# A change to a kernel

A Trainium2 kernel in raw Bass. Each change is traced through the code before it is run; then its result is given, and at the end why.

## The inputs

The reference program's inputs, by name, type and shape:

~~~text
L0_attn_x: float32 [8, 256, 128]
L0_attn_Wq: float32 [128, 128]
L0_attn_Wk: float32 [128, 128]
L0_attn_Wv: float32 [128, 128]
L0_attn_Wo: float32 [128, 128]
L0_attn_lq1: float32 [8]
L0_attn_lk1: float32 [8]
L0_attn_lq2: float32 [8]
L0_attn_lk2: float32 [8]
L0_ffn_Wr: float32 [128, 8]
L0_ffn_br: float32 [8]
L0_ffn_W1: float32 [8, 128, 512]
L0_ffn_b1: float32 [8, 512]
L0_ffn_g1: float32 [8, 512]
L0_ffn_be1: float32 [8, 512]
L0_ffn_W2: float32 [8, 512, 128]
L0_ffn_b2: float32 [8, 128]
L0_ffn_g2: float32 [8, 128]
L0_ffn_be2: float32 [8, 128]
~~~

## The kernel

This version passes the check below. Parts that the changes do not touch are left out, as marked.

~~~python
from contextlib import ExitStack
import math
import concourse.bass as bass
from concourse import mybir
F32 = mybir.dt.float32
BF16 = mybir.dt.bfloat16
I32 = mybir.dt.int32
U32 = mybir.dt.uint32
ALU = mybir.AluOpType
ACT = mybir.ActivationFunctionType
X = mybir.AxisListType.X
P = 128
BATCH, SEQ, DIM = 8, 256, 128
TOK = BATCH * SEQ
TT = TOK // P
# ... lines 16 to 21 stand in the diff
VD = DIM // HEADS
SLOTS, MAXSLOT = 8, 6
LAMBDA_INIT = 0.8 - 0.6 * math.exp(-0.3 * 6)
GUARD = 2.0 ** 60
A_STEPS, B_STEPS, D_STEPS = 10, 5, 5
PACK = 8
def experts(eng, eid, n, count):
    v = eng.value_load(eid[0:1, bass.ds(n, 1)], min_val=0, max_val=NE ** PACK - 1)
    return [(v >> (3 * k)) & (NE - 1) for k in range(count)]
class Steps:
    def __init__(self, eng, sem):
        self.eng, self.sem, self.n = eng, sem, 0
    def __call__(self, ins):
        ins.then_inc(self.sem, 1)
        self.n += 1
        self.eng.wait_ge(self.sem, self.n)
class LoopSteps:
    def __init__(self, eng, sem):
        self.eng, self.sem, self.base, self.n = eng, sem, 0, 0
    def start(self, base):
        self.base, self.n = base, 0
    def __call__(self, ins):
        ins.then_inc(self.sem, 1)
        self.n += 1
        self.eng.wait_ge(self.sem, self.base + self.n)
def build(nc, x, Wq, Wk, Wv, Wo, lq1, lk1, lq2, lk2, Wr, br, W1, b1, g1, be1, W2, b2, g2, be2, out, stages=("f1", "at", "f2")):
    with ExitStack() as ctx:
        def sb(name, shape, dt=F32):
# ... lines 50 to 59 stand in the diff
        xn = sb("xn", [P, TT, DIM])
        w1s = sb("w1s", [P, NE * FF])
        w2s = sb("w2s", [P, NE, FC, DIM])
        w2c = sb("w2c", [P, NE * FC * DIM])
        wrs = sb("wrs", [P, NE])
        rows = sb("rows", [96, P])
        cols = sb("cols", [P, 96])
# ... lines 67 to 73 stand in the diff
        b1p = sb("b1p", [3, NE * FF], BF16)
        ident = sb("ident", [P, P])
        ones = sb("ones", [P, P])
        mean_w = sb("mean_w", [P, P])
        ones16 = sb("ones16", [P, P], BF16)
        before = sb("before", [P, P], BF16)
        eps_c = sb("eps_c", [P, 1])
# ... lines 81 to 88 left out
        mv = sb("mv", [P, TT, 2])
# ... lines 90 to 94 left out
        oh = sb("oh", [P, TOPK, TT, NE])
        m12 = sb("m12", [P, TOPK, TT])
        mw = sb("mw", [P, TT])
        picked = sb("picked", [P, TT, NE], BF16)
        gate = sb("gate", [P, TOPK, TT])
        gden = sb("gden", [P, TT])
# ... lines 101 to 104 left out
        tri = sb("tri", [P, NE, NE])
        rank = sb("rank", [P, TT, NE])
        posf = sb("posf", [P, TOPK * TT])
        posi = sb("posi", [P, TOPK * TT], I32)
# ... lines 109 to 115 stand in the diff
        slot_f = sb("slot_f", [P, 40])
        slot_i = sb("slot_i", [P, 40], U32)
        slot_u = sb("slot_u", [P, 40], U32)
        dest_f = sb("dest_f", [P, 40])
        dest_u = sb("dest_u", [P, 40], U32)
        ecmp = sb("ecmp", [1, 48, NE])
        eidf = sb("eidf", [1, 48])
# ... lines 123 to 142 stand in the diff
        s_ld_w = sem("s_ld_w")
        s_ld_w2 = sem("s_ld_w2")
        s_ld_w1 = sem("s_ld_w1")
        s_bc = sem("s_bc")
        s_ld_a = sem("s_ld_a")
        s_lam = sem("s_lam")
        s_const = sem("s_const")
        s_pool = sem("s_pool")
        s_dve = sem("s_dve")
        s_cols = sem("s_cols")
        s_colc = sem("s_colc")
        s_b1 = sem("s_b1")
        s_b1d = sem("s_b1d")
        s_w2g = sem("s_w2g")
        s_mean = sem("s_mean")
# ... lines 158 to 163 stand in the diff
        mask_k = sb("mask_k", [P, P], BF16)
        neg_half = sb("neg_half", [P, 32])
        wrow = sb("wrow", [P, 4, DIM])
        wqkvo = sb("wqkvo", [P, 4, DIM])
# ... lines 168 to 171 left out
        neg_lam = sb("neg_lam", [P, 1])
        ast = sb("ast", [P, 2, 6])
        amv = sb("amv", [P, 2, 2])
        ave = sb("ave", [P, 2])
# ... lines 176 to 189 stand in the diff
        mx = sb("mx", [P, 2 * SUB])
        mpart = sb("mpart", [P, 2, P], BF16)
        prob = sb("prob", [P, 2, 2, 3 * P])
        rsum = sb("rsum", [P, 2, SUB])
        ow = sb("ow", [P, 2, SUB, VD])
        od = sb("od", [P, 2, HEADS, VD])
        osq = sb("osq", [P, 2, HEADS, VD])
        oms = sb("oms", [P, 2 * HEADS])
        orr = sb("orr", [P, 2 * HEADS])
        vnew = sb("vnew", [P, 2, DIM])
        oT = sb("oT", [P, 2 * P])
# ... lines 201 to 217 stand in the diff
                    sp.wait_ge(S[f"yld{b % 2}"], b // 2 * 32)
                for k in range(TOPK):
                    sp.dma_start(yk[:, k, 2 * b:2 * b + 2, :], rows_k[:, k, 2 * b:2 * b + 2, :]).then_inc(S[f"yld{b % 2}"], 16)
            if last:
                for b in range(BATCH):
                    sp.wait_ge(S["comb"], 2 * b + 2)
                    sp.dma_start(out[b].rearrange("(u p) d -> p u d", p=P), xs[:, 2 * b:2 * b + 2, :]).then_inc(s_out, 16)
        def moe_gpsimd(pool, S):
            pool.wait_ge(S["xnst"], 16)
            pool.wait_ge(S["slot"], 1)
            def gather(n, u):
# ... lines 229 to 250 stand in the diff
                act.wait_ge(S["xnTp"], g + 1)
                if g:
                    act.wait_ge(S["lgp"], g)
# ... lines 254 to 299 stand in the diff
                pe.wait_ge(S["xn"], 4 * g + 4)
                if g >= 2:
                    pe.wait_ge(S["xnTc"], g - 1)
                for j in range(4):
                    last = pe.transpose(bank[g % 2][:, j * P:(j + 1) * P], xn[:, 4 * g + j, :], ident[:])
                last.then_inc(S["xnTp"], 1)
                pe.wait_ge(S["xnTc"], g + 1)
# ... lines 307 to 309 left out
                last.then_inc(S["lgp"], 1)
            pe.wait_ge(S["picked"], 1)
# ... lines 312 to 318 left out
            for t in range(TT):
                last = pe.matmul(bank[4][:, 0:NE], ones16[:], picked[:, t, :], start=(t == 0), stop=(t == TT - 1))
            last.then_inc(S["rankp"], 1)
            for c in range(TOPK * TT):
                if c % 8 == 0:
                    pe.wait_ge(S["oh"], c // 8 + 1)
                last = pe.matmul(bank[5][:, 0:80], oh_lo[:, c, :], oh_hi[:, c, :, :], start=(c == 0), stop=(c == TOPK * TT - 1))
            last.then_inc(S["slotp"], 1)
            pe.wait_ge(S["eid"], 1)
# ... lines 328 to 382 stand in the diff
            for t in range(TT):
                dve.bn_stats(stats[:, t, :], xs[:, t, :]).then_inc(S["lstep"], 1)
            for t in range(TT):
                dve.wait_ge(S["lstep"], t + 1)
                dve.bn_aggr(mv[:, t, :], stats[:, t, :]).then_inc(S["mv"], 1)
            dve.wait_ge(S["sd"], 1)
            step(dve.reciprocal(rstd[:], sdev[:]))
            for t in range(TT):
                dve.tensor_scalar(xn[:, t, :], xs[:, t, :], mv[:, t, 0:1], rstd[:, t:t + 1],
                                  ALU.subtract, ALU.mult).then_inc(S["xn"], 1)
            dve.wait_ge(S["lgp"], 4)
# ... lines 394 to 405 left out
            dve.tensor_tensor(picked[:], oh[:, 0], oh[:, 1], ALU.add).then_inc(S["picked"], 1)
            dve.tensor_tensor(mw[:], m12[:, 1, :], m12[:, 0, :], ALU.subtract).then_inc(S["top"], 1)
            dve.wait_ge(S["rankp"], 1)
# ... lines 409 to 423 left out
            for q in range(4):
# ... lines 425 to 431 left out
                dve.tensor_scalar(oh_hi[:, c, 1, :], oh_hi[:, c, 1, :], row_id[:], None, ALU.mult).then_inc(S["oh"], 1)
# ... lines 433 to 443 left out
            ins.then_inc(S["eid"], 1)
            dve.wait_ge(S["slotp"], 1)
            step(dve.tensor_copy(slot_t[:], bank[5][:, 40:80]))
            step(dve.scalar_tensor_tensor(slot_f[:], bank[5][:, 0:40], float(P), slot_t[:], ALU.mult, ALU.add))
            step(dve.tensor_scalar(slot_i[:], slot_f[:], float(TOK - 1), None, ALU.add))
            dve.tensor_scalar(slot_u[:], slot_i[:], TOK - 1, None, ALU.bitwise_and).then_inc(S["slot"], 1)
            step(dve.scalar_tensor_tensor(dest_f[:], slot_f[:], 0.0, spare[:], ALU.is_equal, ALU.mult))
            dve.tensor_tensor(dest_u[:], dest_f[:], slot_f[:], ALU.add).then_inc(S["dest"], 1)
# ... lines 452 to 515 stand in the diff
                for t in (2 * b, 2 * b + 1):
                    if k:
                        dve.wait_ge(S["pcomb"], t + 1)
                    dve.scalar_tensor_tensor(xs[:, t, :], yk[:, k, t, :], gate[:, k, t:t + 1], xs[:, t, :], ALU.mult, ALU.add
                                             ).then_inc(S["comb" if k else "pcomb"], 1)
        def turns(eng, turn):
            for t in range(3):
                turn(t, t % 2)
            with eng.Fori(0, (BATCH - 3) // 2) as i:
                for u in range(2):
                    turn(i * 2 + (3 + u), (3 + u) % 2)
            for t in range(BATCH - 1, BATCH + 3):
                turn(t, t % 2)
        def stages_of(t):
# ... lines 530 to 535 stand in the diff
                hold_pool(S["pcomb"], b * 2 + 1)
                pool.tensor_tensor(ysum[:], y[:, 0], y[:, 1], ALU.add).then_inc(S["pcomb"], 1)
                hold_pool(S["pcomb"], b * 2 + 2)
                x2 = xs[:, bass.ds(b * 2, 2), :]
                pool.tensor_tensor(x2, x2, ysum[:], ALU.add).then_inc(S["comb"], 1)
            def hold_pool(semaphore, n):
                pool.wait_ge(semaphore, n)
                pool.tensor_tensor(gpad[:, 1:2], eps_c[0:1, :], eps_c[0:1, :], ALU.add)
            def turn(t, par):
# ... lines 545 to 548 left out
                if D_:
                    pool.wait_ge(A["msq"], t - 2)
                    pool.tensor_tensor(orr[:], oms[:], neg_half[:, 0:2 * HEADS], ALU.pow).then_inc(A["rms"], 1)
# ... lines 552 to 555 left out
        def att_scalar(act):
# ... lines 557 to 559 left out
            act.copy(wqkvo[:, 1:3], bank[7][:, P:3 * P].rearrange("p (a b) -> p a b", a=2)).then_inc(A["wTc"], 1)
            act.wait_ge(A["lam"], 1)
            act.activation(lam_e[:], lam_s[:], ACT.Exp).then_inc(A["lame"], 1)
            def turn(t, par):
# ... lines 564 to 569 left out
                def expo(g):
                    act.wait_ge(A["st"], c * 8 + g + 1)
# ... lines 572 to 581 left out
                if C_:
                    act.wait_ge(A["mTp"], c + 1)
                    act.copy(mxT[:], bank[1][:, 0:3 * P // 2].bitcast(BF16)).then_inc(A["mTc"], 1)
# ... lines 585 to 591 left out
                if A_:
                    act.wait_ge(A["xTp"], t + 1)
                    act.copy(axT[:], bank[1][:, 0:2 * P]).then_inc(A["xTc"], 1)
# ... lines 595 to 597 left out
                if A_:
                    for u in range(2):
# ... lines 600 to 603 left out
                        act.copy(qk[:, :, u, :], o[:, 0:2 * DIM].rearrange("p (a b) -> p a b", a=2)).then_inc(A["qkv"], 1)
                        act.copy(vnew[:, u, :], o[:, 2 * DIM:3 * DIM]).then_inc(A["vc"], 1)
# ... lines 606 to 609 left out
                if D_:
                    act.wait_ge(A["oTp"], d + 1)
                    act.copy(oT[:], bank[1][:, 0:2 * P]).then_inc(A["oTc"], 1)
                if C_:
                    expo(6)
                    expo(7)
                if A_:
                    turned(kT, bank[2][:], "k", 0, t, par)
            turns(act, turn)
        def att_tensor(pe):
            pe.wait_ge(s_ld_a, 80)
            for j in range(4):
                last = pe.transpose(bank[7][:, j * P:(j + 1) * P], wrow[:, j, :], ident[:])
            last.then_inc(A["wT"], 1)
            pe.wait_ge(A["wTc"], 1)
            def turn8(src, u, dst):
                for hp in range(HEADS):
# ... lines 627 to 629 left out
            def turn(t, par):
# ... lines 631 to 664 left out
                def values(g):
# ... lines 666 to 669 left out
                    at = dict(tile_position=(0, 32 * (g % 4)))
# ... lines 671 to 738 left out
        def att_vector(dve, step):
            dve.wait_ge(s_ld_a, 80)
            step(dve.tensor_tensor(lam_p[:], lam_in[:, 0:4:2, :], lam_in[:, 1:4:2, :], ALU.mult))
            dve.tensor_reduce(lam_s[:], lam_p[:], X, ALU.add).then_inc(A["lam"], 1)
# ... lines 743 to 747 left out
            def statistics(a):
                for u in range(2):
                    dve.bn_stats(ast[:, u, :], xs[:, bass.ds(a * 2 + u, 1), :]).then_inc(A["astep"], 1)
                    a_step.n += 1
                dve.wait_ge(A["astep"], a_step.base + a_step.n)
                dve.memset(hold[:, 0:1], 0.0)
                for u in range(2):
                    dve.bn_aggr(amv[:, u, :], ast[:, u, :]).then_inc(A["astep"], 1)
                    a_step.n += 1
                dve.wait_ge(A["astep"], a_step.base + a_step.n)
                dve.tensor_scalar(ave[:], amv[:, :, 1], EPS, None, ALU.add).then_inc(A["var"], 1)
            def norm(a):
                dve.wait_ge(A["rs"], a + 1)
                for u in range(2):
# ... lines 762 to 768 stand in the diff
                    a_step(dve.tensor_scalar(qk2, qk2, GUARD, -GUARD, ALU.min, ALU.max))
                a_step(dve.tensor_copy(part[:, j], qk2))
                if j < 2:
                    a_step(dve.tensor_tensor(qk2, qk2, part[:, j], ALU.subtract))
            def pieces(a):
                if not (isinstance(a, int) and a == 0):
# ... lines 775 to 802 left out
            def weigh(d):
# ... lines 804 to 808 left out
                second = rsum[:].rearrange("p u (j s g) -> p (u j) s g", s=2, g=4)[:, :, 1, :]
# ... lines 810 to 836 left out
                    dve.wait_ge(sems["f1"]["comb"], t + 1)
# ... lines 838 to 874 left out
                    assert b_step.n == B_STEPS, b_step.n
                if D_:
                    assert d_step.n == D_STEPS, d_step.n
# ... lines 878 to 884 stand in the diff
            step(dve.tensor_tensor(b1lo[:], b1lo[:], b1hi[:, 1, :], ALU.subtract))
            dve.tensor_copy(b1hi[:, 2, :], b1lo[:]).then_inc(s_b1, 1)
            w2cv = w2c[:].rearrange("p (a c d) -> p a c d", a=NE, c=FC)
            dve.wait_ge(s_b2m, 1)
            for h in range(2):
                step(dve.tensor_copy(b2p[:, 512 * h:512 * h + 512], bank[6 + h][:]))
            dve.sem_inc(s_b2c, 1)
# ... lines 892 to 901 left out
        def weights_tensor(pe):
            pe.wait_ge(s_colc, 1)
            pe.wait_ge(s_ld_w2, 16)
            for h in range(2):
                for a in range(4):
                    e = 4 * h + a
                    o = bank[6 + h][:, a * DIM:(a + 1) * DIM]
                    for c in range(FC):
                        j = 32 + e * FC + c
# ... lines 911 to 916 stand in the diff
                for c in range(FC):
                    last = pe.matmul(bank[1 + h][:].rearrange("p (a d) -> p a d", d=DIM), mean_w[:],
                                     w2cv[:, 4 * h:4 * h + 4, c, :], start=(c == 0), stop=(c == FC - 1))
# ... lines 920 to 924 left out
        def _(sp):
            sp.dma_start(xs[:], x.rearrange("b (u p) d -> p (b u) d", p=P)).then_inc(s_ld_x, 16)
            sp.dma_start(wrs[:], Wr).then_inc(s_ld_w, 16)
            sp.dma_start(rows[0:32, :], g1.rearrange("a (c p) -> (a c) p", p=P)).then_inc(s_ld_w, 16)
            sp.dma_start(rows[32:64, :], be1.rearrange("a (c p) -> (a c) p", p=P)).then_inc(s_ld_w, 16)
# ... lines 930 to 935 stand in the diff
                sp.dma_start(wrow[:, j, :], w).then_inc(s_ld_a, 16)
            sp.wait_ge(s_b1, 1)
            for j in range(3):
                sp.dma_start(b1p[j:j + 1, :], b1hi[:, j, :]).then_inc(s_b1d, 16)
            for k in sems:
                moe_sync(sp, sems[k], k == list(sems)[-1])
            sp.wait_ge(s_out, 16 * BATCH)
        @block.gpsimd
        def _(pool):
            st = Steps(pool, s_pool)
            st(pool.memset(ones[:], 1.0))
            pool.affine_select(out=ident[:], in_=ones[:], compare_op=ALU.is_equal, fill=0.0, base=0,
                               pattern=[[-1, P]], channel_multiplier=1).then_inc(s_const, 1)
            pool.memset(mean_w[:], 1.0 / FF).then_inc(s_const, 1)
            pool.memset(eps_c[:], EPS).then_inc(s_const, 1)
            st(pool.memset(ones16[:], 1.0))
            pool.affine_select(out=before[:], in_=ones16[:], compare_op=ALU.is_gt, fill=0.0, base=0,
                               pattern=[[1, P]], channel_multiplier=-1).then_inc(s_const, 1)
            st(pool.memset(e_lt[:], 1.0))
            pool.affine_select(out=e_lt[:], in_=e_lt[:], compare_op=ALU.is_gt, fill=0.0, base=0,
                               pattern=[[1, NE], [-1, NE]], channel_multiplier=0).then_inc(s_const, 1)
            io = dict(channel_multiplier=0, allow_small_or_imprecise_dtypes=True)
            pool.iota(first_w[:], pattern=[[-1, NE]], base=NE, **io).then_inc(s_const, 1)
            pool.iota(lo_iota[:], pattern=[[1, P]], base=0, **io).then_inc(s_const, 1)
            pool.iota(tile_iota[:], pattern=[[1, 48]], base=0, **io).then_inc(s_const, 1)
            pool.iota(tcol[:], pattern=[[TT, TOPK], [1, TT]], base=0, **io).then_inc(s_const, 1)
            pool.iota(spare[:], pattern=[[P, 40]], base=1 + TOPK * TOK, channel_multiplier=1, allow_small_or_imprecise_dtypes=True).then_inc(s_const, 1)
            pool.iota(row_id[:], pattern=[[0, 1]], base=1, channel_multiplier=1, allow_small_or_imprecise_dtypes=True).then_inc(s_const, 1)
# ... lines 964 to 966 left out
            pool.affine_select(out=mask_k[:], in_=mask_q[:], compare_op=ALU.is_ge, fill=-BIG, base=0,
                               pattern=[[1, P]], channel_multiplier=-1).then_inc(s_const, 1)
            pool.wait_ge(s_const, 12)
            pool.affine_select(out=mask_q[:], in_=mask_q[:], compare_op=ALU.is_ge, fill=-BIG, base=0,
                               pattern=[[-1, P]], channel_multiplier=1).then_inc(s_const, 1)
# ... lines 972 to 976 left out
            st(pool.affine_select(out=sel2[:], in_=sel2[:], compare_op=ALU.is_ge, fill=0.0, base=0,
                                  pattern=[[-64, 2], [-3, HEADS]], channel_multiplier=1))
            st(pool.affine_select(out=sel2[:], in_=sel2[:], compare_op=ALU.is_ge, fill=0.0, base=2,
                                  pattern=[[64, 2], [3, HEADS]], channel_multiplier=-1))
            pool.tensor_tensor(sel[:], sel2[:, 0, :], sel2[:, 1, :], ALU.add).then_inc(s_const, 1)
            st(pool.memset(vaug[:], 0.0))
            pool.memset(vaug[:, :, :, :, VD:VD + 1], 1.0).then_inc(s_const, 1)
# ... lines 984 to 991 stand in the diff
            for h in range(2):
                pool.tensor_tensor(w2c[:].rearrange("p (a d) -> p a d", d=DIM)[:, 16 * h:16 * h + 16, :],
                                  w2s[:, 4 * h:4 * h + 4].rearrange("p a c d -> p (a c) d"),
# ... lines 995 to 1000 stand in the diff
            att_gpsimd(pool, sems["f1"])
            moe_gpsimd(pool, sems["f2"])
        @block.scalar
# ... lines 1004 to 1013 stand in the diff
                att_tensor(pe) if k == "at" else moe_tensor(pe, sems[k], n == 0)
        @block.vector
        def _(dve):
# ... lines 1017 to 1019 left out
            moe_vector(dve, sems["f1"], step, True)
            att_vector(dve, step)
            moe_vector(dve, sems["f2"], step, False)
            for b in range(BATCH):
                combine_vector(dve, sems["f2"], b)
# ... lines 1025 to 1028 left out
def kernel(**inputs):
# ... lines 1030 to 1035 left out
    for name in _INS:
        a = _np.ascontiguousarray(inputs[name])
        arrays[f"in_{name}_dram"] = a
        args.append(nc.dram_tensor(f"in_{name}_dram", a.shape, _mybir.dt.from_np(a.dtype), kind="ExternalInput").ap())
    args.append(nc.dram_tensor("out_0_dram", (BATCH, SEQ, DIM), F32, kind="ExternalOutput").ap())
# ... lines 1041 to 1043 left out
~~~

## The check

Each version is built for the chip and then run in the instruction-level simulator with its race detector on. The run must end, and the outputs must be finite and agree with the reference within bounds. A version can fail by a data race, a semaphore race, a deadlock, NaN or inf, wrong values, a read of memory that it has not written, or a refusal by the build. The simulator fills memory that was never written with NaN and refuses most reads of bytes that still belong to an earlier tile.

## Change 1, to the kernel above

~~~diff
--- before.py
+++ after.py
@@ -16,6 +16,7 @@
 NE, TOPK, FF = 8, 2, 512
 FC = FF // P
 SLOT_TILES = TOPK * TOK // P + NE - 1
+PAIRS = (SLOT_TILES + 1) // 2
 EPS = 1e-5
 BIG = 3.0e38
 HEADS, HD, SUB = 8, 8, 16
@@ -50,10 +51,9 @@
             return ctx.enter_context(nc.sbuf_tensor(name, shape, dt))
         def sem(name):
             return ctx.enter_context(nc.semaphore(name))
-        bank = [ctx.enter_context(nc.psum_tensor(f"bank{i}", [P, 512], F32)) for i in range(3)]
-        quad = ctx.enter_context(nc.psum_tensor("quad", [P, 4, 512], F32))
-        bank += [quad[:, i, :] for i in range(4)]
-        bank.append(ctx.enter_context(nc.psum_tensor("bank7", [P, 512], F32)))
+        banks = ctx.enter_context(nc.psum_tensor("bank", [P, 8, 512], F32))
+        bank = [banks[:, i, :] for i in range(8)]
+        quad = banks[:, 3:7, :]
         xn_dram = nc.dram_tensor("xn_scratch", [TOK, DIM], F32).ap()
         y_dram = nc.dram_tensor("y_scratch", [1 + TOPK * TOK + 40 * P, DIM], F32).ap()
         xs = sb("xs", [P, TT, DIM])
@@ -67,7 +67,14 @@
         b2row = sb("b2row", [1, NE * DIM])
         b2p = sb("b2p", [P, NE * DIM])
         g2b = sb("g2b", [P, NE * DIM])
-        be2b = sb("be2b", [P, NE * DIM])
+        be2r = sb("be2r", [NE, DIM])
+        be2p = sb("be2p", [P, DIM])
+        rep8 = sb("rep8", [NE, P])
+        own_t = sb("own_t", [P, TT])
+        be2x = sb("be2x", [P, TT, DIM])
+        gmix = sb("gmix", [P, TOPK, TT, NE])
+        gsum = sb("gsum", [P, TT * NE])
+        gsT = sb("gsT", [P, P])
         brb = sb("brb", [P, NE])
         b1lo = sb("b1lo", [32, P])
         b1hi = sb("b1hi", [32, 3, P], BF16)
@@ -109,7 +116,8 @@
         hi_i = sb("hi_i", [P, TOPK * TT], I32)
         hi_f = sb("hi_f", [P, TOPK * TT])
         lo_f = sb("lo_f", [P, TOPK * TT])
-        oh_lo = sb("oh_lo", [P, TOPK * TT, P], BF16)
+        wide16 = sb("wide16", [P, 2 * HEADS * 2 * P], BF16)
+        oh_lo = wide16[:].rearrange("p (a e) -> p a e", e=P)
         oh_hi = sb("oh_hi", [P, TOPK * TT, 2, 40], BF16)
         tcol = sb("tcol", [P, TOPK * TT])
         slot_t = sb("slot_t", [P, 40])
@@ -123,20 +131,21 @@
         epk = sb("epk", [1, 2, 40])
         eid = sb("eid", [1, 40], I32)
         xg = sb("xg", [P, 4, DIM])
-        xT = sb("xT", [P, 2, P])
-        hh = sb("hh", [P, 2, FF])
-        hT = sb("hT", [P, 2, FF])
-        st1 = sb("st1", [P, 2, 6])
-        mv1 = sb("mv1", [P, 2, 2])
-        sd1 = sb("sd1", [P, 2, 1])
-        r1 = sb("r1", [P, 2, 1])
-        yy = sb("yy", [P, 2, DIM])
-        st2 = sb("st2", [P, 2, 6])
-        mv2 = sb("mv2", [P, 2, 2])
-        sd2 = sb("sd2", [P, 2, 1])
-        r2 = sb("r2", [P, 2, 1])
-        yz = sb("yz", [P, 2, DIM])
-        yo = sb("yo", [P, 2, DIM])
+        xT = sb("xT", [P, 2, 2, P])
+        wide32 = sb("wide32", [P, 2 * 2 * FF])
+        hh = wide32[:].rearrange("p (u j f) -> p u j f", u=2, j=2)
+        hT = sb("hT", [P, 2, 2, FF])
+        st1 = sb("st1", [P, 2, 2, 6])
+        mv1 = sb("mv1", [P, 2, 2, 2])
+        sd1 = sb("sd1", [P, 2, 2])
+        r1 = sb("r1", [P, 2, 2])
+        yy = sb("yy", [P, 2, 2, DIM])
+        st2 = sb("st2", [P, 2, 2, 6])
+        mv2 = sb("mv2", [P, 2, 2, 2])
+        sd2 = sb("sd2", [P, 2, 2])
+        r2 = sb("r2", [P, 2, 2])
+        yz = sb("yz", [P, 2, 2, DIM])
+        yo = sb("yo", [P, 2, 2, DIM])
         yk = sb("yk", [P, TOPK, TT, DIM])
         ysum = sb("ysum", [P, 2, DIM])
         s_ld_x = sem("s_ld_x")
@@ -158,6 +167,9 @@
         s_w2c = sem("s_w2c")
         s_b2m = sem("s_b2m")
         s_b2c = sem("s_b2c")
+        s_be2m = sem("s_be2m")
+        s_be2c = sem("s_be2c")
+        s_be2x = sem("s_be2x")
         s_out = sem("s_out")
         ident16 = sb("ident16", [P, P], BF16)
         mask_q = sb("mask_q", [P, P], BF16)
@@ -176,14 +188,14 @@
         ars = sb("ars", [P, 2])
         axn = sb("axn", [P, 2, DIM])
         axT = sb("axT", [P, 2 * P])
-        qk = sb("qk", [P, 2, 2, DIM])
-        part = sb("part", [P, 3, 2, 2 * DIM], BF16)
+        qk = hT[:, 0, 0, :].rearrange("p (a u d) -> p a u d", a=2, u=2)
+        part = hT[:, 1].bitcast(BF16).rearrange("p j f -> p (j f)")[:, 0:3 * 4 * DIM].rearrange("p (j w e) -> p j w e", j=3, w=2)
         q6 = sb("q6", [P, 2 * SUB, SLOTS, HD], BF16)
         k6 = sb("k6", [P, 2 * SUB, SLOTS, HD], BF16)
         vaug = sb("vaug", [P, 2, 2, HEADS, 32])
         oTs = sb("oTs", [P, 2, 2, 2 * P])
-        kT = sb("kT", [P, 2, HEADS, 2 * P], BF16)
-        qT = sb("qT", [P, 2, HEADS, 2 * P], BF16)
+        kT = wide16[:].rearrange("p (u g e) -> p u g e", u=2, g=HEADS)
+        qT = wide32[:].bitcast(BF16).rearrange("p (u g e) -> p u g e", u=2, g=HEADS)
         mxT = sb("mxT", [P, 3 * P], BF16)
         sel = sb("sel", [P, HEADS], BF16)
         sel2 = sb("sel2", [P, 2, HEADS])
@@ -201,17 +213,17 @@
         a_names = ("wT wTc lam lame var rs xn xTp xTc proj qkv vc kcopy kTp kTc qTp qTc s smax mparts mTp mTc "
                    "st prob o oTv ot ow msq rms onorm oTp oTc res x2 vaug astep bstep dstep").split()
         A = {n: sem(f"at_{n}") for n in a_names}
-        names = ("mv sd xn xnst xnTp xnTc lgp top gexp gate picked rankp oh slotp slot eid "
+        names = ("mv sd xn xnst xnTp xnTc lgp top gexp picked rankp oh slotp slot eid "
                  "xg0 xg1 xg2 xg3 xTp xTc h relu bn mv1 sq1 hTp hTc A ya mv2 sq2 yz yf yst0 yst1 "
-                 "dest yld0 yld1 pcomb comb lstep").split()
+                 "dest yld0 yld1 pcomb comb lstep gsum gTp gTc be2 be2a").split()
         sems = {k: {n: sem(f"{k}_{n}") for n in names} for k in stages if k != "at"}
         block = ctx.enter_context(nc.Block())
         NCONST = 17
         def moe_sync(sp, S, last):
             sp.wait_ge(S["xn"], TT)
             sp.dma_start(xn_dram.rearrange("(t p) d -> p t d", p=P), xn[:]).then_inc(S["xnst"], 16)
-            sp.wait_ge(S["yst0"], 16 * ((SLOT_TILES + 1) // 2))
-            sp.wait_ge(S["yst1"], 16 * (SLOT_TILES // 2))
+            sp.wait_ge(S["yst0"], 16 * PAIRS)
+            sp.wait_ge(S["yst1"], 16 * (SLOT_TILES - PAIRS))
             rows_k = y_dram[1:1 + TOPK * TOK, :].rearrange("(k t p) d -> p k t d", k=TOPK, p=P)
             for b in range(BATCH):
                 if b >= 2:
@@ -229,22 +241,25 @@
                 pool.indirect_dma_start(out=xg[:, u, :], out_offset=None, in_=xn_dram,
                                         in_offset=bass.IndirectOffsetOnAxis(ap=slot_u[:, n:n + 1], axis=0)
                                         ).then_inc(S[f"xg{u}"], 16)
-            def store(n, u):
-                pool.wait_ge(S["yf"], n + 1)
-                pool.indirect_dma_start(out=y_dram, out_offset=bass.IndirectOffsetOnAxis(ap=dest_u[:, n:n + 1], axis=0),
-                                        in_=yo[:, u, :], in_offset=None).then_inc(S[f"yst{u}"], 16)
+            def store(p, j):
+                pool.wait_ge(S["yf"], p + 1)
+                pool.indirect_dma_start(out=y_dram, out_offset=bass.IndirectOffsetOnAxis(ap=dest_u[:, 2 * p + j:2 * p + j + 1], axis=0),
+                                        in_=yo[:, p % 2, j, :], in_offset=None).then_inc(S[f"yst{p % 2}"], 16)
+            tiles = [range(min(2, SLOT_TILES - 2 * p)) for p in range(PAIRS)]
             for n in range(4):
                 gather(n, n)
             pool.wait_ge(S["dest"], 1)
-            for n in range(SLOT_TILES):
-                if n + 4 < SLOT_TILES:
-                    pool.wait_ge(S["xTp"], n + 1)
-                    gather(n + 4, n % 4)
-                if n >= 2:
-                    store(n - 2, n % 2)
-            store(SLOT_TILES - 2, 1)
-            store(SLOT_TILES - 1, 0)
-        def moe_scalar(act, S):
+            for p in range(PAIRS):
+                if p + 2 < PAIRS:
+                    pool.wait_ge(S["xTp"], p + 1)
+                    for j in tiles[p + 2]:
+                        gather(2 * p + 4 + j, 2 * (p % 2) + j)
+                if p >= 1:
+                    for j in tiles[p - 1]:
+                        store(p - 1, j)
+            for j in tiles[PAIRS - 1]:
+                store(PAIRS - 1, j)
+        def moe_scalar(act, S, first):
             act.wait_ge(S["mv"], TT)
             act.activation(sdev[:], mv[:, :, 1], ACT.Sqrt, bias=eps_c[:]).then_inc(S["sd"], 1)
             for g in range(4):
@@ -254,46 +269,62 @@
                 act.copy(xnT[:], bank[g % 2][:].rearrange("p (a b) -> p a b", a=4)).then_inc(S["xnTc"], 1)
             act.wait_ge(S["top"], 1)
             act.activation(gden[:], mw[:], ACT.Exp).then_inc(S["gexp"], 1)
-            def copy_xT(m, u):
+            if first:
+                act.wait_ge(s_be2m, 1)
+                act.copy(be2p[:], bank[0][:, 0:DIM]).then_inc(s_be2c, 1)
+            act.wait_ge(S["gTp"], 1)
+            act.copy(gsT[:], bank[6][:, 0:P]).then_inc(S["gTc"], 1)
+            def copy_xT(m, u, k=2):
                 act.wait_ge(S["xTp"], m + 1)
                 if not (isinstance(m, int) and m < 2):
                     act.wait_ge(S["h"], m - 1)
-                act.copy(xT[:, u, :], bank[0][:, 0:P]).then_inc(S["xTc"], 1)
-            def relu(m, u):
+                act.copy(xT[:, u, 0:k, :], bank[0][:, 0:k * P].rearrange("p (j e) -> p j e", j=k)).then_inc(S["xTc"], 1)
+            def relu(m, u, k=2):
                 act.wait_ge(S["h"], m + 1)
                 if not (isinstance(m, int) and m < 2):
                     act.wait_ge(S["hTp"], m - 1)
                     act.wait_ge(S["bn"], m - 1)
-                act.activation(hh[:, u, :], bank[1 + u][:], ACT.Relu).then_inc(S["relu"], 1)
-            def sqrt1(m, u):
+                act.activation(hh[:, u, 0:k, :], banks[:, 1 + 2 * u:1 + 2 * u + k, :], ACT.Relu).then_inc(S["relu"], 1)
+            def sqrt1(m, u, k=2):
                 act.wait_ge(S["mv1"], m + 1)
-                act.activation(sd1[:, u, :], mv1[:, u, 1:2], ACT.Sqrt, bias=eps_c[:]).then_inc(S["sq1"], 1)
-            def sqrt2(m, u):
+                act.activation(sd1[:, u, 0:k], mv1[:, u, 0:k, 1], ACT.Sqrt, bias=eps_c[:]).then_inc(S["sq1"], 1)
+            def sqrt2(m, u, k=2):
                 act.wait_ge(S["mv2"], m + 1)
-                act.activation(sd2[:, u, :], mv2[:, u, 1:2], ACT.Sqrt, bias=eps_c[:]).then_inc(S["sq2"], 1)
-            def body(n, u, do_x=True, do_h=True, lag=True):
+                act.activation(sd2[:, u, 0:k], mv2[:, u, 0:k, 1], ACT.Sqrt, bias=eps_c[:]).then_inc(S["sq2"], 1)
+            def finish(m, u, k=2):
+                act.wait_ge(S["yz"], m + 1)
+                if not (isinstance(m, int) and m < 2):
+                    act.wait_ge(S[f"yst{u}"], (m - u) * 16)
+                for j in range(k):
+                    last = act.activation(yo[:, u, j, :], yz[:, u, j, :], ACT.Copy, scale=r2[:, u, j:j + 1])
+                last.then_inc(S["yf"], 1)
+            def body(n, u, kx=2, kh=2, k=2, lag=True):
                 act.wait_ge(S["hTp"], n + 1)
                 if not (isinstance(n, int) and n < 2):
                     act.wait_ge(S["A"], n - 1)
-                act.copy(hT[:, u, :], bank[3 + u][:]).then_inc(S["hTc"], 1)
-                if do_x:
-                    copy_xT(n + 2, u)
-                sqrt1(n, u)
-                if do_h:
-                    relu(n + 1, 1 - u)
+                act.copy(hT[:, u, 0:k, :], banks[:, 5:5 + k, :]).then_inc(S["hTc"], 1)
+                if kx:
+                    copy_xT(n + 2, u, kx)
+                sqrt1(n, u, k)
                 if lag:
                     sqrt2(n - 1, 1 - u)
+                if kh:
+                    relu(n + 1, 1 - u, kh)
+                if lag:
+                    finish(n - 1, 1 - u)
             copy_xT(0, 0)
             copy_xT(1, 1)
             relu(0, 0)
             body(0, 0, lag=False)
             body(1, 1)
-            with act.Fori(1, (SLOT_TILES - 3) // 2) as i:
+            with act.Fori(1, PAIRS // 2 - 2) as i:
                 for u in range(2):
                     body(i * 2 + u, u)
-            for n in range(SLOT_TILES - 3, SLOT_TILES):
-                body(n, n % 2, do_x=n + 2 < SLOT_TILES, do_h=n + 1 < SLOT_TILES)
-            sqrt2(SLOT_TILES - 1, (SLOT_TILES - 1) % 2)
+            left = [min(2, max(0, SLOT_TILES - 2 * p)) for p in range(PAIRS + 2)]
+            for n in range(PAIRS - 4, PAIRS):
+                body(n, n % 2, kx=left[n + 2], kh=left[n + 1], k=left[n])
+            sqrt2(PAIRS - 1, (PAIRS - 1) % 2, left[PAIRS - 1])
+            finish(PAIRS - 1, (PAIRS - 1) % 2, left[PAIRS - 1])
         def moe_tensor(pe, S, first):
             pe.wait_ge(s_const, NCONST)
             for g in range(4):
@@ -328,55 +359,70 @@
             if first:
                 weights_tensor(pe)
                 pe.wait_ge(s_ld_w1, 16)
+            pe.wait_ge(S["gsum"], 1)
+            pe.wait_ge(s_b2c, 1)
+            pe.transpose(bank[6][:, 0:P], gsum[:], ident[:]).then_inc(S["gTp"], 1)
+            pe.wait_ge(S["gTc"], 1)
+            pe.wait_ge(s_be2x, 1)
+            for q in range(4):
+                pe.matmul(bank[3 + q][:], gsT[:], be2x[:, 4 * q:4 * q + 4, :], start=True, stop=True).then_inc(S["be2"], 1)
             pe.wait_ge(s_w2c, 2)
             pe.wait_ge(s_b1d, 48)
             pe.wait_ge(s_b2c, 1)
-            def turn_x(m, i, q):
-                pe.wait_ge(S[f"xg{q}"], i * 16 + 16)
+            def turn_x(m, i, u, k=2):
                 if not (isinstance(m, int) and m == 0):
                     pe.wait_ge(S["xTc"], m)
-                pe.transpose(bank[0][:, 0:P], xg[:, q, :], ident[:]).then_inc(S["xTp"], 1)
-            def hidden(m, u, e):
+                for j in range(k):
+                    pe.wait_ge(S[f"xg{2 * u + j}"], i * 16 + 16)
+                    last = pe.transpose(bank[0][:, j * P:j * P + P], xg[:, 2 * u + j, :], ident[:])
+                last.then_inc(S["xTp"], 1)
+            def hidden(m, u, es):
                 pe.wait_ge(S["xTc"], m + 1)
                 if not (isinstance(m, int) and m < 2):
                     pe.wait_ge(S["relu"], m - 1)
-                pe.matmul(bank[1 + u][:], ones16[0:3, :], b1p[:, bass.ds(e * FF, FF)], start=True, stop=False)
-                pe.matmul(bank[1 + u][:], xT[:, u, :], w1s[:, bass.ds(e * FF, FF)], start=False, stop=True).then_inc(S["h"], 1)
-            def turn_h(n, u):
+                for j, e in enumerate(es):
+                    pe.matmul(bank[1 + 2 * u + j][:], ones16[0:3, :], b1p[:, bass.ds(e * FF, FF)], start=True, stop=False)
+                    last = pe.matmul(bank[1 + 2 * u + j][:], xT[:, u, j, :], w1s[:, bass.ds(e * FF, FF)], start=False, stop=True)
+                last.then_inc(S["h"], 1)
+            def turn_h(n, u, k=2):
                 pe.wait_ge(S["relu"], n + 1)
                 if not (isinstance(n, int) and n == 0):
                     pe.wait_ge(S["hTc"], n)
-                for c in range(FC):
-                    last = pe.transpose(bank[3 + u][:, c * P:c * P + P], hh[:, u, c * P:(c + 1) * P], ident[:])
+                for j in range(k):
+                    for c in range(FC):
+                        last = pe.transpose(bank[5 + j][:, c * P:c * P + P], hh[:, u, j, c * P:(c + 1) * P], ident[:])
                 last.then_inc(S["hTp"], 1)
-            def second(n, u, e):
+            def second(n, u, es):
                 pe.wait_ge(S["hTc"], n + 1)
-                if not (isinstance(n, int) and n < 2):
-                    pe.wait_ge(S["ya"], n - 1)
-                for c in range(FC):
-                    last = pe.matmul(bank[5 + u][:, 0:DIM], hT[:, u, c * P:(c + 1) * P],
-                                     w2c[:, bass.ds(e * (FC * DIM) + c * DIM, DIM)], start=(c == 0), stop=(c == FC - 1))
+                if not (isinstance(n, int) and n < 1):
+                    pe.wait_ge(S["ya"], n)
+                for j, e in enumerate(es):
+                    for c in range(FC):
+                        last = pe.matmul(bank[7][:, j * DIM:(j + 1) * DIM], hT[:, u, j, c * P:(c + 1) * P],
+                                         w2c[:, bass.ds(e * (FC * DIM) + c * DIM, DIM)], start=(c == 0), stop=(c == FC - 1))
                 last.then_inc(S["A"], 1)
-            def body(n, i, q, e, do_x=True, do_h=True):
-                turn_h(n, q % 2)
-                if do_x:
-                    turn_x(n + 2, i + (q + 2) // 4, (q + 2) % 4)
-                if do_h:
-                    hidden(n + 1, 1 - q % 2, e[1])
-                second(n, q % 2, e[0])
+            def body(n, i, u, e, kx=2, kh=2, k=2):
+                turn_h(n, u, k)
+                if kx:
+                    turn_x(n + 2, i + 1, u, kx)
+                if kh:
+                    hidden(n + 1, 1 - u, e[2:2 + kh])
+                second(n, u, e[0:k])
             turn_x(0, 0, 0)
             turn_x(1, 0, 1)
-            e = experts(pe, eid, 0, 5)
-            hidden(0, 0, e[0])
-            for n in range(4):
-                body(n, 0, n, e[n:])
-            with pe.Fori(1, (SLOT_TILES - 3) // 4) as i:
-                e = experts(pe, eid, i * 4, 5)
-                for q in range(4):
-                    body(i * 4 + q, i, q, e[q:])
-            e = experts(pe, eid, SLOT_TILES - 3, 3)
-            for n in range(SLOT_TILES - 3, SLOT_TILES):
-                body(n, n // 4, n % 4, e[n - SLOT_TILES + 3:], do_x=n + 2 < SLOT_TILES, do_h=n + 1 < SLOT_TILES)
+            e = experts(pe, eid, 0, 6)
+            hidden(0, 0, e[0:2])
+            pe.wait_ge(S["be2a"], 4)
+            for n in range(2):
+                body(n, 0, n, e[2 * n:])
+            with pe.Fori(1, PAIRS // 2 - 2) as i:
+                e = experts(pe, eid, i * 4, 6)
+                for u in range(2):
+                    body(i * 2 + u, i, u, e[2 * u:])
+            left = [min(2, max(0, SLOT_TILES - 2 * p)) for p in range(PAIRS + 2)]
+            e = experts(pe, eid, 2 * PAIRS - 8, 7)
+            for n in range(PAIRS - 4, PAIRS):
+                body(n, n // 2, n % 2, e[2 * (n - PAIRS + 4):], kx=left[n + 2], kh=left[n + 1], k=left[n])
         def moe_vector(dve, S, step, first):
             if first:
                 dve.wait_ge(s_ld_x, 16)
@@ -452,64 +498,83 @@
             dve.wait_ge(S["gexp"], 1)
             step(dve.tensor_scalar(m12[:, 0, :], gden[:], 2.0, 2.0, ALU.mult, ALU.add))
             step(dve.reciprocal(gate[:, 0, :], m12[:, 0, :]))
-            dve.tensor_tensor(gate[:, 1, :], gate[:, 0, :], gden[:], ALU.mult).then_inc(S["gate"], 1)
+            step(dve.tensor_tensor(gate[:, 1, :], gate[:, 0, :], gden[:], ALU.mult))
+            for k in range(TOPK):
+                step(dve.tensor_tensor(gmix[:, k], oh[:, k], gate[:, k, :, None].to_broadcast([P, TT, NE]), ALU.mult))
+            dve.tensor_tensor(gsum[:], gmix[:, 0].rearrange("p t a -> p (t a)"), gmix[:, 1].rearrange("p t a -> p (t a)"),
+                              ALU.add).then_inc(S["gsum"], 1)
             if first:
                 weights_vector(dve, step)
+            for q in range(4):
+                dve.wait_ge(S["be2"], q + 1)
+                x4 = xs[:, 4 * q:4 * q + 4, :]
+                dve.tensor_tensor(x4, x4, bank[3 + q][:].rearrange("p (t d) -> p t d", t=4), ALU.add).then_inc(S["be2a"], 1)
             ls = LoopSteps(dve, S["lstep"])
             PER = 4
-            def stats1(m, u):
+            def stats1(m, u, k=2):
                 dve.wait_ge(S["relu"], m + 1)
                 if not (isinstance(m, int) and m < 2):
                     dve.wait_ge(S["sq1"], m - 1)
-                dve.bn_stats(st1[:, u, :], hh[:, u, :]).then_inc(S["bn"], 1)
+                for j in range(k):
+                    last = dve.bn_stats(st1[:, u, j, :], hh[:, u, j, :])
+                last.then_inc(S["bn"], 1)
                 dve.wait_ge(S["bn"], m + 1)
                 dve.memset(hold[:, 0:1], 0.0)
-                dve.bn_aggr(mv1[:, u, :], st1[:, u, :]).then_inc(S["mv1"], 1)
-            def y_part(m, u, e):
+                for j in range(k):
+                    last = dve.bn_aggr(mv1[:, u, j, :], st1[:, u, j, :])
+                last.then_inc(S["mv1"], 1)
+            def y_part(m, u, es):
+                k = len(es)
                 ls.start(m * PER + TT)
                 dve.wait_ge(S["sq1"], m + 1)
-                ls(dve.reciprocal(r1[:, u, :], sd1[:, u, :]))
+                ls(dve.reciprocal(r1[:, u, 0:k], sd1[:, u, 0:k]))
                 dve.wait_ge(S["A"], m + 1)
-                dve.scalar_tensor_tensor(yy[:, u, :], bank[5 + u][:, 0:DIM], r1[:, u, :],
-                                         b2p[:, bass.ds(e * DIM, DIM)], ALU.mult, ALU.add).then_inc(S["ya"], 1)
+                for j, e in enumerate(es):
+                    last = dve.scalar_tensor_tensor(yy[:, u, j, :], bank[7][:, j * DIM:(j + 1) * DIM], r1[:, u, j:j + 1],
+                                                    b2p[:, bass.ds(e * DIM, DIM)], ALU.mult, ALU.add)
+                last.then_inc(S["ya"], 1)
                 dve.wait_ge(S["ya"], m + 1)
-                ls(dve.tensor_scalar(yy[:, u, :], yy[:, u, :], 0.0, None, ALU.max))
-                dve.bn_stats(st2[:, u, :], yy[:, u, :]).then_inc(S["lstep"], 1)
+                ls(dve.tensor_scalar(yy[:, u, 0:k, :], yy[:, u, 0:k, :], 0.0, None, ALU.max))
+                for j in range(k):
+                    last = dve.bn_stats(st2[:, u, j, :], yy[:, u, j, :])
+                last.then_inc(S["lstep"], 1)
                 dve.wait_ge(S["lstep"], m * PER + TT + 3)
                 dve.memset(hold[:, 1:2], 0.0)
-                dve.bn_aggr(mv2[:, u, :], st2[:, u, :]).then_inc(S["mv2"], 1)
-            def y_norm(m, u, e):
+                for j in range(k):
+                    last = dve.bn_aggr(mv2[:, u, j, :], st2[:, u, j, :])
+                last.then_inc(S["mv2"], 1)
+            def y_norm(m, u, es):
+                k = len(es)
                 ls.base, ls.n = m * PER + TT, 3
-                dve.wait_ge(S["mv2"], m + 1)
-                dve.scalar_tensor_tensor(yz[:, u, :], yy[:, u, :], mv2[:, u, 0:1], g2b[:, bass.ds(e * DIM, DIM)],
-                                         ALU.subtract, ALU.mult).then_inc(S["yz"], 1)
                 dve.wait_ge(S["sq2"], m + 1)
-                ls(dve.reciprocal(r2[:, u, :], sd2[:, u, :]))
                 if not (isinstance(m, int) and m < 2):
-                    dve.wait_ge(S[f"yst{u}"], (m - u) * 8)
-                dve.scalar_tensor_tensor(yo[:, u, :], yz[:, u, :], r2[:, u, :], be2b[:, bass.ds(e * DIM, DIM)],
-                                         ALU.mult, ALU.add).then_inc(S["yf"], 1)
-            def body(n, u, e=None, do_h=True):
-                if e is not None:
-                    y_part(n - 1, 1 - u, e)
-                if do_h:
-                    stats1(n + 1, 1 - u)
-                if e is not None:
-                    y_norm(n - 1, 1 - u, e)
+                    dve.wait_ge(S["yf"], m - 1)
+                dve.reciprocal(r2[:, u, 0:k], sd2[:, u, 0:k]).then_inc(S["lstep"], 1)
+                for j, e in enumerate(es):
+                    last = dve.scalar_tensor_tensor(yz[:, u, j, :], yy[:, u, j, :], mv2[:, u, j, 0:1], g2b[:, bass.ds(e * DIM, DIM)],
+                                                    ALU.subtract, ALU.mult)
+                last.then_inc(S["yz"], 1)
+            def body(n, u, es=None, kh=2):
+                if es is not None:
+                    y_part(n - 1, 1 - u, es)
+                    y_norm(n - 1, 1 - u, es)
+                if kh:
+                    stats1(n + 1, 1 - u, kh)
+            left = [min(2, max(0, SLOT_TILES - 2 * p)) for p in range(PAIRS + 2)]
             stats1(0, 0)
-            e = experts(dve, eid, 0, 3)
+            e = experts(dve, eid, 0, 2)
             body(0, 0)
-            for n in range(1, 4):
-                body(n, n % 2, e[n - 1])
-            with dve.Fori(1, (SLOT_TILES - 3) // 4) as i:
-                e = experts(dve, eid, i * 4 - 1, 4)
-                for q in range(4):
-                    body(i * 4 + q, q % 2, e[q])
-            e = experts(dve, eid, SLOT_TILES - 4, 4)
-            for n in range(SLOT_TILES - 3, SLOT_TILES):
-                body(n, n % 2, e[n - SLOT_TILES + 3], do_h=n + 1 < SLOT_TILES)
-            y_part(SLOT_TILES - 1, 0, e[3])
-            y_norm(SLOT_TILES - 1, 0, e[3])
+            body(1, 1, e)
+            with dve.Fori(1, PAIRS // 2 - 2) as i:
+                e = experts(dve, eid, i * 4 - 2, 4)
+                for u in range(2):
+                    body(i * 2 + u, u, e[2 * u:2 * u + 2])
+            e = experts(dve, eid, 2 * PAIRS - 10, 8)
+            for n in range(PAIRS - 4, PAIRS):
+                body(n, n % 2, e[2 * (n - PAIRS + 4):2 * (n - PAIRS + 4) + 2], kh=left[n + 1])
+            e = experts(dve, eid, SLOT_TILES - 1, 1)
+            y_part(PAIRS - 1, (PAIRS - 1) % 2, e)
+            y_norm(PAIRS - 1, (PAIRS - 1) % 2, e)
         def combine_vector(dve, S, b):
             dve.wait_ge(S[f"yld{b % 2}"], 32 * (b // 2) + 32)
             for k in range(TOPK):
@@ -530,6 +595,8 @@
             return [not isinstance(t, int) or 0 <= t - k < BATCH for k in range(4)]
         def att_gpsimd(pool, S):
             def combine(b, par):
+                if isinstance(b, int) and b == 0:
+                    pool.wait_ge(S["be2a"], 4)
                 hold_pool(S[f"yld{par}"], (b - par) * 16 + 32)
                 y = yk[:, :, bass.ds(b * 2, 2), :]
                 pool.tensor_tensor(y, y, gate[:, :, bass.ds(b * 2, 2)][:, :, :, None].to_broadcast([P, TOPK, 2, DIM]), ALU.mult).then_inc(S["pcomb"], 1)
@@ -762,7 +829,7 @@
                     last = dve.tensor_scalar(axn[:, u, :], xs[:, bass.ds(a * 2 + u, 1), :].rearrange("p a e -> p (a e)"),
                                              amv[:, u, 0:1], ars[:, u:u + 1], ALU.subtract, ALU.mult)
                 last.then_inc(A["xn"], 1)
-            qk2 = qk[:].rearrange("p a u e -> p a (u e)")
+            qk2 = qk.rearrange("p a u e -> p a (u e)")
             def split(a, j):
                 if j == 0:
                     dve.wait_ge(A["qkv"], a * 2 + 2)
@@ -878,7 +945,7 @@
             turns(dve, turn)
             dve.wait_ge(A["x2"], BATCH)
         def weights_vector(dve, step):
-            dve.wait_ge(s_ld_w, 16 * 6)
+            dve.wait_ge(s_ld_w, 16 * 7)
             step(dve.tensor_copy(b1hi[:, 0, :], b1s[:]))
             step(dve.tensor_tensor(b1lo[:], b1s[:], b1hi[:, 0, :], ALU.subtract))
             step(dve.tensor_copy(b1hi[:, 1, :], b1lo[:]))
@@ -911,6 +978,8 @@
                         pe.matmul(o, cols[:, j:j + 1].to_broadcast([P, P]), w2s[:, e, c, :], start=(c == 0), stop=False)
                     last = pe.matmul(o, ones[0:1, :], b2row[:, e * DIM:(e + 1) * DIM], start=False, stop=True)
             last.then_inc(s_b2m, 1)
+            pe.matmul(bank[0][:, 0:DIM], rep8[:], be2r[:], start=True, stop=True
+                      ).then_inc(s_be2m, 1)
             w2cv = w2c[:].rearrange("p (a c d) -> p a c d", a=NE, c=FC)
             for h in range(2):
                 pe.wait_ge(s_w2g, h + 1)
@@ -930,6 +999,7 @@
             sp.dma_start(rows[64:96, :], b1.rearrange("a (c p) -> (a c) p", p=P)).then_inc(s_ld_w, 16)
             sp.dma_start(b1s[:], b1.rearrange("a (c p) -> (a c) p", p=P)).then_inc(s_ld_w, 16)
             sp.dma_start(b2row[:], b2.rearrange("(o a) d -> o (a d)", o=1)).then_inc(s_ld_w, 16)
+            sp.dma_start(be2r[:], be2).then_inc(s_ld_w, 16)
             sp.dma_start(w2s[:].rearrange("p a c d -> p (a c) d"), W2.rearrange("a (c p) d -> p (a c) d", p=P)).then_inc(s_ld_w2, 16)
             sp.dma_start(w1s[:].rearrange("p (a f) -> p a f", a=NE), W1.rearrange("a p f -> p a f")).then_inc(s_ld_w1, 16)
             for j, w in enumerate((Wq, Wk, Wv, Wo)):
@@ -984,8 +1054,12 @@
             pool.wait_ge(s_const, 16)
             pool.dma_start(brb[:], br.rearrange("(o a) -> o a", o=1).to_broadcast([P, NE])).then_inc(s_bc, 16)
             pool.dma_start(g2b[:], g2.rearrange("(o a) d -> o (a d)", o=1).to_broadcast([P, NE * DIM])).then_inc(s_bc, 16)
-            pool.dma_start(be2b[:], be2.rearrange("(o a) d -> o (a d)", o=1).to_broadcast([P, NE * DIM])).then_inc(s_bc, 16)
-            pool.wait_ge(s_bc, 48)
+            st(pool.tensor_copy(rep8[:].rearrange("p (t a) -> p t a", a=NE), ident[0:NE, None, 0:NE].to_broadcast([NE, TT, NE])))
+            st(pool.affine_select(out=own_t[:], in_=ones[:, 0:TT], compare_op=ALU.is_ge, fill=0.0, base=0,
+                                  pattern=[[-NE, TT]], channel_multiplier=1))
+            st(pool.affine_select(out=own_t[:], in_=own_t[:], compare_op=ALU.is_ge, fill=0.0, base=NE - 1,
+                                  pattern=[[NE, TT]], channel_multiplier=-1))
+            pool.wait_ge(s_bc, 32)
             pool.memset(gden[:], 0.0).then_inc(s_const, 1)
             pool.wait_ge(s_colc, 1)
             pool.wait_ge(s_ld_w2, 16)
@@ -995,6 +1069,9 @@
                                   cols[:, 16 * h:16 * h + 16, None].to_broadcast([P, 16, DIM]), ALU.mult).then_inc(s_w2g, 1)
             for j, w in enumerate((lq1, lk1, lq2, lk2)):
                 pool.dma_start(lam_in[:, j, :], w.rearrange("(o a) -> o a", o=1).to_broadcast([P, HD])).then_inc(s_lam, 16)
+            pool.wait_ge(s_be2c, 1)
+            pool.tensor_tensor(be2x[:], be2p[:, None, :].to_broadcast([P, TT, DIM]), own_t[:, :, None].to_broadcast([P, TT, DIM]),
+                               ALU.mult).then_inc(s_be2x, 1)
             pool.wait_ge(s_lam, 64)
             pool.memset(gpad[:, 0:1], 0.0).then_inc(s_ld_a, 16)
             moe_gpsimd(pool, sems["f1"])
@@ -1004,10 +1081,10 @@
         def _(act):
             act.wait_ge(s_const, NCONST)
             for k in stages:
-                att_scalar(act) if k == "at" else moe_scalar(act, sems[k])
+                att_scalar(act) if k == "at" else moe_scalar(act, sems[k], k == stages[0])
         @block.tensor
         def _(pe):
-            pe.wait_ge(s_ld_w, 16 * 6)
+            pe.wait_ge(s_ld_w, 16 * 7)
             pe.wait_ge(s_const, NCONST)
             pe.transpose(bank[6][:, 0:96], rows[:], ident[0:96, 0:96]).then_inc(s_cols, 1)
             for n, k in enumerate(stages):
~~~

### Trace

1. Hunks in order.
- `PAIRS` = (39+1)//2 = 20, since `SLOT_TILES` = 32+7 = 39.
- PSUM becomes one tensor `banks`; `quad` = banks 3..6.
- `be2b` gives way to `be2r`, `be2p`, `rep8`, `own_t`, `be2x`, `gmix`, `gsum`, `gsT`.
- `oh_lo` and `kT` share `wide16`; `hh` and `qT` share `wide32`; `qk` and `part` lie in `hT`. Loop buffers gain a tile index j.
- New semaphores: `s_be2m`, `s_be2c`, `s_be2x`, `gsum gTp gTc be2 be2a`; `gate` is dropped.
- `moe_sync`: the final waits on `yst0`, `yst1` are rewritten.
- `moe_gpsimd`: gathers and stores go by pairs.
- `moe_scalar`: copies `be2p` and `gsT`; new `finish` writes `yo`.
- `moe_tensor`: `gsum` transpose into bank 6, be2 matmuls into banks 3..6; loop uses banks 0, 1..4, 5..6, 7.
- `moe_vector`: `gmix`, `gsum`, add into `xs`; loop by pairs.
- `combine` waits `be2a`; `s_ld_w` goes to 7 loads; `s_bc` to 32; pool builds `rep8`, `own_t`, `be2x`.

2. Store counts. `store(p, j)` increments `yst{p % 2}` by 16. Even pairs 0..18: 10 pairs × 2 = 20 stores, 320 = `16 * PAIRS`. Odd pairs 1..17 give 18, pair 19 gives 1: 19 stores, 304 = `16 * (SLOT_TILES - PAIRS)`. `finish(m, u)` waits `(m - u) * 16`: m=2 gives 32, both stores of pair 0; m=19 gives 288, the 18 stores of pairs 1..17. Could a later store fill the count? Pair m's stores need `yf >= m + 1`, which this `finish` itself gives, so no.

3. Gathers. Slots 0..3 hold pairs 0 and 1. At p, after `xTp >= p + 1`, pair p+2 goes to slots `2 * (p % 2) + j`. `turn_x` for pair m waits `(m//2)*16 + 16`: body(0, 0) passes i+1 = 1, 32. Body(17, 8, 1) turns pair 19 with kx=1 and waits `xg2 >= 160`; slot 2 receives pairs 1, 3..19, ten gathers. The counts agree.

4. Loop coverage and experts. `Fori(1, 8)` covers n = 2..15, the tail 16..19. PE: `experts(pe, eid, i * 4, 6)` holds tiles 2n.. for n=2i; u=1 takes e[2:], with tiles 4i+2..4i+5. The tail starts at 32 with 7 tiles; n=18 gives `hidden(19)` e[6] = tile 38. DVE: i=1 starts at tile 2 = pair 1, right for `y_part(n - 1)` at n=2; tail starts at 30 = pair 15. All counts stay within `PACK` = 8.

5. Deadlock in the loop? ACT body(n): `hT` copy(n), `copy_xT(n+2)`, `sqrt1(n)`, `sqrt2(n-1)`, `relu(n+1)`, `finish(n-1)`. DVE body(n): `y_part(n-1)`, `y_norm(n-1)`, `stats1(n+1)`. `sqrt2(n-1)` needs `y_part(n-1)`, which needs `sq1` of the previous ACT body and `second(n-1)`, which itself waits `hTc >= n` and `ya >= n-1`. `y_norm(n-1)` needs `sqrt2(n-1)`, placed before `relu(n+1)`. `finish(m)` needs stores of pair m-2, issued at pool trip m-1 after `xTp >= m`. No cycle forms.

6. PSUM banks in the loop. Before the loop banks 5..6 held, among others, `slot` results (read before `slot`, which gates the gathers and thus `turn_x`), `gsT` (`gTc`) and be2 results; `pe.wait_ge(S["be2a"], 4)` precedes `turn_h(0)`. `hidden(0)` runs before that wait but writes banks 1, 2 only. Bank 7: `second(n)` waits `ya >= n`; the two groups run one after the other, so the second `start` clears only bits, not finished data. Bank 0: the `rep8` matmul follows `xnTc >= 4`; ACT's `be2p` copy precedes its `gsT` copy, whose `gTc` PE awaits before `turn_x(0)`. Whether the `weights_tensor` readers of banks 1, 2 finish before `s_w2c` is in lines left out. The be2 write into bank 5 follows `gsum`, issued on DVE after several `step` waits behind the slot reads.

7. The `lstep` counter. Per pair m, base 4m+16: the reciprocal gives base+1, the max base+2, last `bn_stats` base+3, all waited on. In `y_norm`, `dve.reciprocal(r2...).then_inc(S["lstep"], 1)` gives base+4 = 4(m+1)+16, and the `ls(...)` wait is gone. The next wait on `lstep` is in `y_part(m+1)`: `ls(dve.reciprocal(r1...))` waits 4(m+1)+17, after both increments; only the full sum meets it. No other increment can stand in, so no semaphore race here.

8. Is `r2` ordered for its new reader? ACT reads it in `finish` after `yz >= m + 1`. `yz` rides on the last `scalar_tensor_tensor`, not on the reciprocal, and DVE never waits on the reciprocal before that. The Trainium skill's "PSUM — Partial Sum Buffer" calls the VectorE queue strict FIFO; "VectorE: DVE Perf Modes" warns about same-engine read-after-write. The same assumption, that an increment on the last instruction covers earlier ones on that engine, carries every `last.then_inc` in `norm(a)` (`A["xn"]` over two DVE writes read by PE). The read is cross-engine behind a completion increment of a later in-order instruction; it stays a residual doubt, not a shown fault.

9. Reads in `y_norm`. `dve.wait_ge(S["mv2"], m + 1)` is removed; `sq2 >= m + 1` follows `sqrt2(m)`, which waited `mv2 >= m + 1`. `yy` was settled by the waited max. The overwrite of `r2`, `yz` waits `yf >= m - 1`, that is `finish(m-2)`. The old code's read of `yz` without its own wait is gone. Overwrites of `mv2[:, u]` by `y_part(m+2)` follow `sq2` and later `lstep` waits.

10. Second layer. `gsT`, `gsum`, `gmix` are rewritten long after their f1 readers. The add into `xs` follows DVE's reads of `xs` for `xn`; `be2` derives from `gsum`, downstream of `lgp >= 4`, hence `xn >= 16`. Pool's `combine` now waits `be2a >= 4`; f2's combine is on DVE after those adds and many waits. Whether a left-out line still names `S["gate"]` cannot be seen.

11. Values. `rep8[a, (t a')]` = δ, so `be2p[p]` = `be2[p % 8]`. `own_t[p, t]` = 1 for 8t ≤ p ≤ 8t+7. `gsT[(t a), token]` against `be2x[(t a), t', :]` yields Σ gate·be2 for tile t'. `finish` gives (y−mean)·g2·r2, so the sum matches. `xn` is taken before the add. `ident` is ready for `rep8` after `s_const >= 16`; `rep8` is `st`-waited before the 17th `s_const` increment.

12. Aliases. `part` takes 1536 of 2048 bf16 in `hT[:, 1]`; `qT` 4096 bf16 = `wide32`; `kT` 4096. ACT writes `qk`, `kT` after `finish(19)`, behind `A >= 20` through DVE. In f2, `oh_lo` and `hh` follow `A["x2"] >= BATCH`. How `kT` is first read is left out. Space: `be2x` adds 8 KiB, doubled loop buffers about 13 KiB, aliases and `be2b` free about 25 KiB. Semaphores grow by 11; named ones come to about 145.

13. Legality. Relu reads two banks in one access; "Advanced Engine Details and Errata" states trn2 permits this. Each matmul output is one bank. `ACT.Copy` with a pointer `scale` is new; a scale pointer is an ordinary ACTIVATE operand.

14. Weighing. Counts, banks and values close. The riskiest new access is ACT's read of `r2` in `finish`, closed by `act.wait_ge(S["yz"], m + 1)` on the later DVE instruction; next comes reuse of `wide16`, `wide32`, `hT` across stages. The forecast is a pass, with a data race as the main alternative.

Verdict before the run: it passes the check (chance of passing: 62 in 100).

### Result

The version failed with a data race.

~~~text
PsumBankConflict: PSUM bank conflict (core 0): DVE READ(bank) and the earlier PE WRITE(bank) both use PSUM bank 7, partitions 0-31, and nothing orders them: the earlier instruction is PE instruction #585 and engine DVE is only synchronized with PE instructions through #581.
Prior Instruction I-2692 :  PE Matmult out=[dt.float32@bank_set+3968:[[4096, 128], [1, 128]]] in=[dt.float32@ident_set:[[128, 128], [1, 128]], dt.float32@wrow_set+384:[[512, 128], [1, 128]]] start_tensor_calc=True stop_tensor_calc=True is_transpose=True tile_size=(128, 128) tile_position=(0, 0)  update:S[at_wT]++1
Current Instruction I-5968 : DVE TensorScalarPtr out=[dt.float32@yy_set+256:[[512, 128], [1, 128]]] in=[dt.float32@bank_set+3584:[[4096, 128], [1, 128]], dt.float32@r1_set+2:[[4, 128], [1, 1]], dt.float32@b2p_set:R[DVE_tmp_5975][[1024, 128], [1, 128]]] op0=AluOpType.mult reverse0=False op1=AluOpType.add reverse1=False apply_transpose=False is_tensor_scalar_addr=False is_scalar_tensor_tensor=True is_tensor_tensor_scan=False negate_second_output=False  update:S[f1_ya]++1
~~~

## Trying a fix

The message names a DVE read of bank 7 (offset 3584, `yy_set+256`, `r1_set+2`: u=1, j=0) in the `scalar_tensor_tensor` of `y_part`, and the last of four `wrow` transposes in `att_tensor`, PE #585. DVE is synchronized with PE through #581, the matmul whose `A` it awaited. `second(19)` waits only `ya >= 19`, so after it PE enters `att_tensor`, which waits `s_ld_a >= 80` alone, and overwrites bank 7 while pair 19's result is still to be read. The change set this off by moving the second matmul's output from `bank[5 + u]` to `bank[7]`. PE must wait for all 20 `ya` increments before those transposes. Moving the transposes to another bank would need other, likely left-out, readers changed. In f2 the bank-7 writes follow `xn`, hence `x2`; they need no wait.

~~~diff
--- before.py
+++ after.py
@@ -686,4 +686,5 @@
         def att_tensor(pe):
             pe.wait_ge(s_ld_a, 80)
+            pe.wait_ge(sems["f1"]["ya"], PAIRS)
             for j in range(4):
                 last = pe.transpose(bank[7][:, j * P:(j + 1) * P], wrow[:, j, :], ident[:])
~~~

`ya` is incremented once per pair, 20 times in f1, by the last bank-7 reader of the pair, so the transposes now follow every read. DVE reaches the twentieth after `A >= 20`, already issued by PE, and needs nothing from attention for it, so no deadlock forms. The wait takes no space. The remaining risk is a fault that this one hid: the shared buffers `wide16`, `wide32` and `hT` in attention and the second layer, partly in left-out lines. Chance of passing: 77 in 100.

The patched version passed the check.

The run confirms that the `ya` wait is enough for the check; the patched version was not run on a chip. It cures the fault. It holds the four `wrow` transposes back only until DVE's last read of bank 7; the rest of the last `y_part` may still run beside them. The same wait could stand at the end of `moe_tensor`. "`second(19)` waits only `ya >= 19`" is false: it also waits `hTc >= 20`, though neither orders PE behind DVE's last read. One reader of the transposes is printed, `act.copy(wqkvo[:, 1:3], bank[7][:, P:3 * P].rearrange("p (a b) -> p a b", a=2))`, and would have to change if they moved; that further readers stand in left-out lines is a guess.

## Why change 1 failed

The deciding rule is that two engines on one PSUM bank and quadrant need an order. The Trainium skill's "PSUM — Partial Sum Buffer" adds that disjoint columns still collide. A chip is exposed too (not run): besides the collision, the j = 0 transpose overwrites the columns DVE reads. Before the change the loop left bank 7 alone, and `pe.wait_ge(s_b2c, 1)` covered DVE's `b2p` copy from it.

The trace in hindsight. Step 6 stopped too early: "Bank 7: `second(n)` waits `ya >= n`" holds inside the loop, but the step took the bank's users to end there. Step 12 followed the SBUF aliases across the stage boundary and never did so for PSUM. The printed `att_tensor` shows `pe.transpose(bank[7][:, j * P:(j + 1) * P], wrow[:, j, :], ident[:])`, and the stage order puts it straight after `moe_tensor`. Step 14's "Counts, banks and values close" was therefore false.

Step 12's "about 145" semaphores is the count before the change; the printed names give 39 + 2 × 47 + 23 = 156. Its "about 13 KiB" for the doubled loop buffers is nearer 12: 1 for `xT`, 4 each for `hh` and `hT`, and 1 each for `yy`, `yz` and `yo`.

The `r2` doubt of steps 8 and 14 was not the cause. The patched version keeps those lines, and its simulator pass settles nothing about the chip.

To carry over. When a change moves a loop's accumulator to another PSUM bank, list every printed use of that bank, including the next stage's first PE writes. Check that the next access by another engine is ordered after the loop's last read, by a wait for its final semaphore count or by another chain of waits. An in-loop wait that covers only the previous trip does not give that order.
